# Filler matmuls in the TensorE prologue to keep its clock up, and removal of a semaphore

A Trainium2 kernel in raw Bass, reviewed for correctness before it was run.

## The reference

~~~python
import numpy as np
import jax
import jax.numpy as jnp
def _softmax(x, axis=-1):
    return jax.nn.softmax(x, axis=axis)
def _gelu(x):
    return jax.nn.gelu(x, approximate=True)
def _silu(x):
    return jax.nn.silu(x)
def _sigmoid(x):
    return jax.nn.sigmoid(x)
def _layernorm(x, axis=-1, eps=1e-05):
    m = jnp.mean(x, axis=axis, keepdims=True)
    v = jnp.var(x, axis=axis, keepdims=True)
    return (x - m) / jnp.sqrt(v + eps)
def _scatter_add(tgt, idx, src, axis=0):
    return tgt.at[idx].add(src)
def _segment_sum(src, seg, n):
    return jax.ops.segment_sum(src, seg, n)
kernel_name = 'mk_xattn_ffn_d1_seqx_r8_200a4c'
def setup_inputs(seed: int=0):
    np.random.seed(seed)
    _w = jnp.asarray
    def _rec_inputs():
        import jax
        import jax.numpy as jnp
        _rk = jax.random.key(seed)
        x = -0.0002928 + 1 * jax.random.normal(jax.random.fold_in(_rk, 1), (4, 256, 128), jnp.float32)
        _lenS = 256 - jax.random.randint(jax.random.fold_in(_rk, 7), (4,), 0, max(1, 256 // 4) + 1, jnp.int32)
        _lenS2 = 256 - jax.random.randint(jax.random.fold_in(_rk, 8), (4,), 0, max(1, 256 // 4) + 1, jnp.int32)
        _ctx_1024P = jax.random.normal(jax.random.fold_in(_rk, 11), (4, 16, 128), jnp.float32)
        _ctx_1024c = jax.random.dirichlet(jax.random.fold_in(_rk, 511), 0.3 * jnp.ones((16,), jnp.float32), (4, 256))
        _ctx_1024t = jnp.einsum('bsk,bkd->bsd', _ctx_1024c, _ctx_1024P)
        _ctx_1024t = _ctx_1024t * jax.lax.rsqrt(jnp.mean(jnp.square(_ctx_1024t)) + 1e-12) * 0.953939
        ctx_1024 = -1.39393e-06 + 0.999914 * (_ctx_1024t + 0.3 * jax.random.normal(jax.random.fold_in(_rk, 611), (4, 256, 128), jnp.float32))
        return (x, ctx_1024)
    x, ctx_1024 = _rec_inputs()
    def _L0_xattn_setup():
        import jax, jax.numpy as jnp
        import numpy as np
        N_HEAD = 16
        MAX_SEQ_LEN = 256
        RATIO = 1
        NEG_INF = -jnp.inf
        def make_alibi_bias(n_head: int, max_seq_len: int, ratio: int) -> jnp.ndarray:
            s = jnp.arange(max_seq_len)[None, :] * ratio
            t = jnp.arange(max_seq_len * ratio)[:, None]
            bias = (s - t).astype(jnp.float32)
            bias = jnp.where(bias > 0, NEG_INF, bias)
            m = jnp.cumprod(jnp.full((n_head,), 2.0 ** (-8.0 / n_head), dtype=jnp.float32))
            return bias[None, :, :] * m[:, None, None]
        key = jax.random.key(seed)
        kq, kk, kv = jax.random.split(key, 3)
        B, T, D = (2, 256, 128)
        return {'q': jax.random.normal(kq, (B, T, D), dtype=jnp.float32), 'k': jax.random.normal(kk, (B, T, D), dtype=jnp.float32), 'v': jax.random.normal(kv, (B, T, D), dtype=jnp.float32)}
    _L0_xattn_all = _L0_xattn_setup()
    _L0_xattn_in = {k: v for k, v in _L0_xattn_all.items() if k in ()}
    del _L0_xattn_all
    def _L0_ffn_setup():
        import jax, jax.numpy as jnp
        import numpy as np
        HIDDEN = 128
        FFN = 512
        NUM_EXPERTS = 8
        TOP_K = 2
        BATCH, SEQ = (2, 256)
        key = jax.random.key(seed)
        ks = jax.random.split(key, 6)
        s_h = 1.0 / np.sqrt(HIDDEN)
        s_f = 1.0 / np.sqrt(FFN)
        return {'hidden_states': jax.random.normal(ks[0], (BATCH, SEQ, HIDDEN), jnp.float32), 'gate_w': jax.random.uniform(ks[1], (HIDDEN, NUM_EXPERTS), jnp.float32, -s_h, s_h), 'gate_b': jax.random.uniform(ks[2], (NUM_EXPERTS,), jnp.float32, -s_h, s_h), 'w1': jax.random.uniform(ks[3], (NUM_EXPERTS, HIDDEN, FFN), jnp.float32, -s_h, s_h), 'w3': jax.random.uniform(ks[4], (NUM_EXPERTS, HIDDEN, FFN), jnp.float32, -s_h, s_h), 'w2': jax.random.uniform(ks[5], (NUM_EXPERTS, FFN, HIDDEN), jnp.float32, -s_f, s_f)}
    _L0_ffn_all = _L0_ffn_setup()
    _L0_ffn_in = {k: v for k, v in _L0_ffn_all.items() if k in ('gate_w', 'gate_b', 'w1', 'w3', 'w2')}
    del _L0_ffn_all
    return {'x': x, 'ctx_1024': ctx_1024, 'L0_ffn_gate_w': _L0_ffn_in['gate_w'], 'L0_ffn_gate_b': _L0_ffn_in['gate_b'], 'L0_ffn_w1': _L0_ffn_in['w1'], 'L0_ffn_w3': _L0_ffn_in['w3'], 'L0_ffn_w2': _L0_ffn_in['w2']}
def reference(x, ctx_1024, L0_ffn_gate_w, L0_ffn_gate_b, L0_ffn_w1, L0_ffn_w3, L0_ffn_w2):
    import jax
    import jax.numpy as jnp
    def _L0_xattn_ref(q, k, v):
        import jax, jax.numpy as jnp
        import numpy as np
        N_HEAD = 16
        MAX_SEQ_LEN = 256
        RATIO = 1
        NEG_INF = -jnp.inf
        def make_alibi_bias(n_head: int, max_seq_len: int, ratio: int) -> jnp.ndarray:
            s = jnp.arange(max_seq_len)[None, :] * ratio
            t = jnp.arange(max_seq_len * ratio)[:, None]
            bias = (s - t).astype(jnp.float32)
            bias = jnp.where(bias > 0, NEG_INF, bias)
            m = jnp.cumprod(jnp.full((n_head,), 2.0 ** (-8.0 / n_head), dtype=jnp.float32))
            return bias[None, :, :] * m[:, None, None]
        B, T, D = q.shape
        S = k.shape[1]
        H = N_HEAD
        dh = D // H
        qh = q.reshape(B, T, H, dh).transpose(0, 2, 1, 3)
        kh = k.reshape(B, S, H, dh).transpose(0, 2, 1, 3)
        vh = v.reshape(B, S, H, dh).transpose(0, 2, 1, 3)
        scores = jnp.einsum('bhtd,bhsd->bhts', qh, kh) / jnp.sqrt(jnp.float32(dh))
        bias = make_alibi_bias(H, MAX_SEQ_LEN, RATIO)[:, -T:, -S:]
        attn = jax.nn.softmax(scores + bias[None], axis=-1)
        out = jnp.einsum('bhts,bhsd->bhtd', attn, vh)
        return out.transpose(0, 2, 1, 3).reshape(B, T, D)
    def _L0_ffn_ref(hidden_states, gate_w, gate_b, w1, w3, w2):
        import jax, jax.numpy as jnp
        import numpy as np
        HIDDEN = 128
        FFN = 512
        NUM_EXPERTS = 8
        TOP_K = 2
        BATCH, SEQ = (2, 256)
        B, S, D = hidden_states.shape
        T = B * S
        x = hidden_states.reshape(T, D)
        logits = x @ gate_w + gate_b
        probs = jax.nn.softmax(logits.astype(jnp.float32), axis=-1)
        top_w, top_idx = jax.lax.top_k(probs, TOP_K)
        top_w = top_w / jnp.sum(top_w, axis=-1, keepdims=True)
        combine = jnp.zeros((T, NUM_EXPERTS), jnp.float32)
        combine = combine.at[jnp.arange(T)[:, None], top_idx].set(top_w)
        combine = combine.astype(x.dtype)
        h = jax.nn.silu(jnp.einsum('td,edf->tef', x, w1)) * jnp.einsum('td,edf->tef', x, w3)
        out_e = jnp.einsum('tef,efd->ted', h, w2)
        out = jnp.einsum('ted,te->td', out_e, combine)
        return out.reshape(B, S, D)
    x = x + _L0_xattn_ref(_layernorm(x, axis=-1), ctx_1024, ctx_1024)
    x = x + _L0_ffn_ref(_layernorm(x, axis=-1), L0_ffn_gate_w, L0_ffn_gate_b, L0_ffn_w1, L0_ffn_w3, L0_ffn_w2)
    return x
_drawn_inputs = setup_inputs
def setup_inputs(seed=0):
    import zlib
    import numpy as np
    out = dict(_drawn_inputs(seed))
    spreads = {}
    factors = {'L0_ffn_gate_b': 4.325}
    for name, (base, spread) in spreads.items():
        noise = np.random.default_rng([zlib.crc32(name.encode()), seed]).standard_normal(out[name].shape)
        drawn = base * np.exp(spread * noise) if base else spread * noise
        out[name] = jnp.asarray(drawn.astype(out[name].dtype))
    for name, factor in factors.items():
        out[name] = (out[name] * factor).astype(out[name].dtype)
    return out
~~~

## The kernel before

This version passed the check below.

Parts that the change does not touch are left out, as marked.

~~~python
from contextlib import ExitStack
import numpy as np
import concourse.bass as bass
from concourse import mybir
P = 128
BATCH, SEQ, D = 4, 256, 128
HEADS, HEAD_DIM = 16, 8
EXPERTS, FFN, TOP_K = 8, 512, 2
EPS = 1e-5
TILES = BATCH * SEQ // P
TPB = SEQ // P
GROUPS = HEADS // 4
ROWS = 32
QK_COLS = 3 * HEAD_DIM
MAX_COL = QK_COLS + 4
VCOLS = HEAD_DIM + 1
VHIGH = 4 * VCOLS
VROWS = 2 * VHIGH
HALF = HEADS // 2
SCORE_COLS = SEQ + P
FT = FFN // P
TOKENS = BATCH * SEQ
CHUNK = 512
CHUNKS = TOKENS // CHUNK
UNITS = 2 * CHUNKS * FT
LAG = 4
def constants():
# ... lines 28 to 31 left out
    token = np.arange(SEQ, dtype=np.float32).reshape(TPB, P).T[:, :, None]
    q = np.zeros((P, TPB, HEADS, 8), np.float32)
    k = np.zeros((P, TPB, HEADS, 8), np.float32)
    down = (-token * slope).astype(np.float32)
    q[..., 0], q[..., 1] = high(slope), slope - high(slope)
# ... lines 37 to 44 left out
def build(nc, x, ctx_in, gate_w, gate_b, w1, w3, w2, consts, out, c_dram):
    F32, F32R, BF16 = mybir.dt.float32, mybir.dt.float32r, mybir.dt.bfloat16
    ALU, ACT, AX = mybir.AluOpType, mybir.ActivationFunctionType, mybir.AxisListType
    ds = bass.ds
    with ExitStack() as stack:
        def sb(name, shape, dt=F32):
            return stack.enter_context(nc.sbuf_tensor(name, shape, dt))
        def sem(name):
            return stack.enter_context(nc.semaphore(name))
# ... lines 54 to 56 left out
        q_const = cf[:, 3 * P:3 * P + n_const].rearrange("p (n c) -> p n c", c=8)
        k_const = cf[:, 3 * P + n_const:3 * P + 2 * n_const].rearrange("p (n c) -> p n c", c=8)
        fold = cf[0:VROWS, 3 * P + 2 * n_const:]
        cb = sb("cb", [P, 3, P], BF16)
        x_in = sb("x_in", [P, TILES, D])
        k_in = sb("k_in", [P, TPB, D])
        v_in = sb("v_in", [P, TPB, D])
        gate_sb = sb("gate_sb", [P, EXPERTS])
        bias_sb = sb("bias_sb", [P, EXPERTS])
        w1_sb = sb("w1_sb", [P, EXPERTS * FFN])
        w3_sb = sb("w3_sb", [P, EXPERTS * FFN])
        w2_sb = sb("w2_sb", [P, EXPERTS * FFN])
        bn = sb("bn", [P, TILES, 6])
        stats = sb("stats", [P, TILES * 2])
        veps = sb("veps", [P, TILES])
        power = sb("power", [P, TILES])
        rstd = sb("rstd", [P, TILES])
        q_nat = sb("q_nat", [P, TPB * HEADS, ROWS])
        k_nat = sb("k_nat", [P, TPB * HEADS, ROWS])
        qk_t = sb("qk_t", [P, GROUPS, 2, SEQ], F32R)
        q_max_t = sb("q_max_t", [P, GROUPS, SEQ], F32R)
        neg_max = sb("neg_max", [P, TPB, 4])
        max_nat = sb("max_nat", [P, TPB, 4, ROWS])
        zeros = sb("zeros", [P, TPB * D])
        v_pad = sb("v_pad", [P, TPB * HEADS * VROWS + VROWS], F32R)
        probs = [sb(f"probs{i}", [P, 2, SCORE_COLS]) for i in range(2)]
        p_high = [[sb(f"p_high{i}{h}", [P, 2, SCORE_COLS], F32R) for h in range(2)]
                  for i in range(2)]
        p_low = [[sb(f"p_low{i}{h}", [P, 2, SCORE_COLS], F32R) for h in range(2)]
                 for i in range(2)]
        o_t = sb("o_t", [VROWS, GROUPS, SEQ])
        r_den = sb("r_den", [P, TPB, HALF])
        attn = sb("attn", [P, TPB, HALF, HEAD_DIM])
        x_mid = sb("x_mid", [P, TILES, D])
        x_norm = sb("x_norm", [P, TILES, D])
        xh = sb("xh", [P, TOKENS], F32R)
        xl = sb("xl", [P, TOKENS], F32R)
        gate_hl = sb("gate_hl", [P, 2, EXPERTS], F32R)
        logits = sb("logits", [P, TILES, EXPERTS])
        row = sb("row", [P, TILES])
        prob = sb("prob", [P, TILES, EXPERTS])
        top = sb("top", [P, TILES, 8])
        rest = sb("rest", [P, TILES, EXPERTS])
        comb = sb("comb", [P, EXPERTS, TILES])
        comb_t = sb("comb_t", [P, EXPERTS * TILES])
        comb_all = [sb(f"comb_all{i}", [P, TOKENS]) for i in range(2)]
        wh = [[sb(f"wh{m}_{i}", [P, FFN], F32R) for m in range(3)] for i in range(2)]
        wl = [[sb(f"wl{m}_{i}", [P, FFN], F32R) for m in range(3)] for i in range(2)]
        silu = [sb(f"silu{i}", [P, CHUNK]) for i in range(2)]
        hid = [sb(f"hid{i}", [P, CHUNK]) for i in range(2)]
        hh = [sb(f"hh{i}", [P, CHUNK], F32R) for i in range(4)]
        hl = [sb(f"hl{i}", [P, CHUNK], F32R) for i in range(4)]
        part = [sb(f"part{i}", [P, CHUNK]) for i in range(2)]
        acc = sb("acc", [P, CHUNKS, CHUNK])
        y = x_norm
        banks = stack.enter_context(nc.psum_tensor("banks", [P, 8, 512], F32))
        s1 = banks[:, 0:2]
        s2 = [banks[:, 2:4], banks[:, 4:6]]
        pv = banks[:, 6]
        misc = banks[:, 7]
        g_ps = [banks[:, 0], banks[:, 1]]
        u_ps = [banks[:, 2], banks[:, 3]]
        d_ps = [banks[:, 4], banks[:, 5]]
        k_rows = k_nat[:, :, 0:QK_COLS].rearrange("p n (r c) -> p n r c", c=HEAD_DIM)
        w_sb = (w1_sb, w3_sb, w2_sb)
        first_s1 = ((s1, banks[:, 5:7]), (banks[:, 2:4], s1), (banks[:, 5:7], s1))
        by_sums = pv[:, SEQ:SEQ + TPB * VROWS].rearrange("p (t c) -> p t c", t=TPB)
        in_misc = misc[:, 0:TPB * VROWS].rearrange("p (t c) -> p t c", t=TPB)
        def diagonal(bank):
            return bank.rearrange("p (a b) -> p a b", b=SEQ)[:, :, 0:P]
        const_in = sem("const_in")
        first_in = sem("first_in")
        k_loaded = sem("k_loaded")
        v_loaded = sem("v_loaded")
        rest_in = sem("rest_in")
        gate_in = sem("gate_in")
        w_first_in = sem("w_first_in")
        w_in = sem("w_in")
        comb_out = sem("comb_out")
        comb_in = [sem(f"comb_in{i}") for i in range(2)]
        out_sem = sem("out_sem")
        dve_chain = sem("dve_chain")
        pool_chain = sem("pool_chain")
        masks_ready = sem("masks_ready")
        var_ready = sem("var_ready")
        power_ready = sem("power_ready")
        rstd_ready = sem("rstd_ready")
        q_nat_ready = sem("q_nat_ready")
        k_nat_ready = sem("k_nat_ready")
        v_ready = [sem(f"v_ready{i}") for i in range(2)]
        stacked = sem("stacked")
        stack_kept = sem("stack_kept")
        s1_done = [sem(f"s1_done{i}") for i in range(2)]
        max_done = [sem(f"max_done{i}") for i in range(2)]
        max_split = sem("max_split")
        max_turned = sem("max_turned")
        q_max_ready = sem("q_max_ready")
        s2_done = [sem(f"s2_done{i}") for i in range(2)]
        exp_done = [sem(f"exp_done{i}") for i in range(2)]
        low_done = [sem(f"low_done{i}") for i in range(2)]
        pv_done = [sem(f"pv_done{i}") for i in range(2)]
        pv_kept = sem("pv_kept")
        pv_turned = [sem(f"pv_turned{i}") for i in range(2)]
        attn_done = [sem(f"attn_done{i}") for i in range(2)]
        x_norm_ready = sem("x_norm_ready")
        x_turned = sem("x_turned")
        xh_ready = sem("xh_ready")
        xl_ready = sem("xl_ready")
        gate_ready = sem("gate_ready")
        logits_done = sem("logits_done")
        shifted = sem("shifted")
        gate_exp = sem("gate_exp")
        logits_kept = sem("logits_kept")
        comb_turned = sem("comb_turned")
        k_high = sem("k_high")
        w_first_high = sem("w_first_high")
        w_first = sem("w_first")
        w_high = sem("w_high")
        w_split = [sem(f"w_split{i}") for i in range(2)]
        up_done = sem("up_done")
        silu_done = [sem(f"silu_done{i}") for i in range(2)]
        mul_done = [sem(f"mul_done{i}") for i in range(2)]
        hh_done = [sem(f"hh_done{i}") for i in range(4)]
        hl_done = [sem(f"hl_done{i}") for i in range(4)]
        down_done = [sem(f"down_done{i}") for i in range(4)]
        scaled = [sem(f"scaled{i}") for i in range(2)]
        summed = [sem(f"summed{i}") for i in range(2)]
        y_turned = sem("y_turned")
        y_ready = sem("y_ready")
        def after(n):
            return n + 1
        block = stack.enter_context(nc.Block())
        X_PIECES = ((0, 4), (4, 8))
        FIRST_WEIGHTS = ((0, 0), (0, 1), (0, 2), (1, 0), (1, 1))
        LAST = BATCH - 1
        PAIRS = EXPERTS // 2
        @block.sync
        def _(sp):
            tiled = lambda a: a.rearrange("(n p) d -> p n d", p=P)
            sp.dma_start(x_in[:, 0:TPB], tiled(x)[:, 0:TPB]).then_inc(first_in, 16)
            sp.dma_start(k_in[:], tiled(ctx_in)[:, 0:TPB]).then_inc(k_loaded, 16)
            sp.dma_start(v_in[:], tiled(ctx_in)[:, 0:TPB]).then_inc(v_loaded, 16)
            sp.dma_start(x_in[:, TPB:], tiled(x)[:, TPB:]).then_inc(rest_in, 16)
            sp.dma_start(gate_sb[:], gate_w).then_inc(gate_in, 16)
            sp.dma_start(bias_sb[:], gate_b.partition_broadcast(P)).then_inc(gate_in, 16)
            def load_weights(experts, signal):
                for w_sb_, w in ((w1_sb, w1), (w3_sb, w3)):
                    sp.dma_start(w_sb_[:].rearrange("p (e f) -> p e f", e=EXPERTS)[:, experts],
                                 w.rearrange("e d f -> d e f")[:, experts]).then_inc(signal, 16)
                tiles = slice(experts.start * FT, experts.stop * FT)
                sp.dma_start(w2_sb[:].rearrange("p (n d) -> p n d", d=D)[:, tiles],
                             w2.rearrange("(n p) d -> p n d", p=P)[:, tiles]).then_inc(signal, 16)
            def load_keys(b):
                sp.wait_ge(k_nat_ready, b)
                sp.dma_start(k_in[:], tiled(ctx_in)[:, ds(TPB * b, TPB)]).then_inc(k_loaded, 16)
            def load_values(b):
                sp.wait_ge(v_ready[0], b)
                sp.wait_ge(v_ready[1], b)
                sp.dma_start(v_in[:], tiled(ctx_in)[:, ds(TPB * b, TPB)]).then_inc(v_loaded, 16)
            load_weights(slice(0, 2), w_first_in)
            load_keys(1)
            load_weights(slice(2, EXPERTS), w_in)
            with sp.Fori(1, LAST) as b:
                load_values(b)
                load_keys(b + 1)
            load_values(LAST)
            sp.wait_ge(comb_turned, 1)
            for q in range(P // 32):
                sp.dma_start(c_dram[:, 32 * q:32 * q + 32].rearrange("(c i) j -> i c j", i=32),
                             comb_t[32 * q:32 * q + 32, :].rearrange("i (c j) -> i c j", j=32))\
                    .then_inc(comb_out, 16)
# ... lines 228 to 232 left out
            for i in range(2):
                load_comb(i, i)
            with sp.Fori(1, PAIRS) as pair:
                for i in range(2):
                    for c in range(CHUNKS):
                        sp.wait_ge(scaled[c], after(2 * pair + (i - 1)))
                    load_comb(i, 2 * pair + i)
            flat = tiled(out)
            half = TILES // 2
            for c in range(2):
                sp.wait_ge(y_ready, c + 1)
                sp.dma_start(flat[:, c * half:(c + 1) * half],
                             y[:, c * half:(c + 1) * half]).then_inc(out_sem, 16)
            sp.wait_ge(out_sem, 32)
        @block.tensor
        def _(pe):
            for s in (*pv_done, *pv_turned, up_done, *down_done):
                pe.sem_inc(s, 1)
            def stack_group(g, bank):
                for nat, at in ((q_nat, 0), (k_nat, SEQ)):
                    for t in range(TPB):
                        src = nat[:, t * HEADS + 4 * g:t * HEADS + 4 * g + 4, :]
                        last = nc.tensor.transpose(bank[:, at + t * P:at + (t + 1) * P],
                                                   src.rearrange("p h r -> p (h r)"), ident)
                last.then_inc(stacked, 1)
            def masked(banks_, mask):
                for j in range(2):
                    nc.tensor.matmul(diagonal(banks_[:, j]), cb[:, 0, :],
                                     mask.unsqueeze(1).broadcast_to([P, 2, P]),
                                     start=True, stop=False, skip_group_check=True)
            def rows_of(half, j):
                return slice(ROWS * (2 * half + j), ROWS * (2 * half + j + 1))
            def scores_for_maxima(g, half, s1=s1):
                masked(s1, cb[:, 1, :])
                for j in range(2):
                    q, k = qk_t[rows_of(half, j), g, 0, :], qk_t[rows_of(half, j), g, 1, :]
                    nc.tensor.matmul(s1[:, j, P:P + SEQ], q[:, P:SEQ], k[:, 0:SEQ],
                                     start=False, stop=False, skip_group_check=True)
                for j in range(2):
                    q, k = qk_t[rows_of(half, j), g, 0, :], qk_t[rows_of(half, j), g, 1, :]
                    last = nc.tensor.matmul(s1[:, j, 0:P], q[:, 0:P], k[:, 0:P],
                                            start=False, stop=True, skip_group_check=True)
                last.then_inc(s1_done[half], 1)
            def scores_for_exp(g, half):
                masked(s2[half], cb[:, 2, :])
                for j in range(2):
                    q, k = q_max_t[rows_of(half, j), g, :], qk_t[rows_of(half, j), g, 1, :]
                    nc.tensor.matmul(s2[half][:, j, 0:SEQ], k[:, 0:P], q[:, 0:SEQ],
                                     start=False, stop=False, skip_group_check=True)
                for j in range(2):
                    q, k = q_max_t[rows_of(half, j), g, :], qk_t[rows_of(half, j), g, 1, :]
                    last = nc.tensor.matmul(s2[half][:, j, SEQ:SEQ + P], k[:, P:SEQ], q[:, P:SEQ],
                                            start=False, stop=True, skip_group_check=True)
                last.then_inc(s2_done[half], 1)
            def values(g, half):
                sums = pv[0:VROWS, 0:SEQ]
                for j in range(2):
                    h = 4 * g + 2 * half + j
                    first, final = 2 * half + j == 0, 2 * half + j == 3
                    for t, cols, to in ((0, slice(0, SEQ), sums),
                                        (1, slice(SEQ, SEQ + P), sums[:, P:SEQ])):
                        own = v_pad[:, (t * HEADS + h) * VROWS:(t * HEADS + h + 1) * VROWS]
                        nc.tensor.matmul(to, own, p_high[g % 2][half][:, j, cols],
                                         start=first and t == 0, stop=False,
                                         skip_group_check=True)
                        last = nc.tensor.matmul(to, own, p_low[g % 2][half][:, j, cols],
                                                start=False, stop=final and t == 1,
                                                skip_group_check=True)
                last.then_inc(pv_done[half], 1)
            def turn_max():
                for t in range(TPB):
                    last = nc.tensor.transpose(misc[:, t * P:(t + 1) * P],
                                               max_nat[:, t].rearrange("p h r -> p (h r)"), ident)
                last.then_inc(max_turned, 1)
            def turn_values(grp, to):
                for t in range(TPB):
                    for i in range(2):
                        last = nc.tensor.matmul(to[:, t, i * VHIGH:(i + 1) * VHIGH],
                                                o_t[:, 2 * grp + i, t * P:(t + 1) * P], fold,
                                                start=True, stop=True)
                last.then_inc(pv_turned[grp], 1)
            def turn_x(tiles):
                for i, t in enumerate(tiles):
                    last = nc.tensor.transpose(misc[:, i * P:(i + 1) * P], x_norm[:, t, :], ident)
                last.then_inc(x_turned, 1)
            pe.wait_ge(const_in, 16)
            pe.wait_ge(q_nat_ready, 1)
            pe.wait_ge(k_nat_ready, 1)
            stack_group(0, misc)
            stack_group(1, banks[:, 2])
            pe.wait_ge(masks_ready, 1)
            pe.wait_ge(stack_kept, 1)
            scores_for_maxima(0, 0)
            stack_group(2, banks[:, 3])
            stack_group(3, banks[:, 4])
            scores_for_maxima(0, 1, first_s1[0][1])
            pe.wait_ge(stack_kept, 3)
            scores_for_maxima(1, 0, first_s1[1][0])
            pe.wait_ge(max_done[0], 1)
            scores_for_maxima(1, 1, first_s1[1][1])
            pe.wait_ge(max_split, 1)
            turn_max()
            pe.wait_ge(max_done[1], 1)
            scores_for_maxima(2, 0, first_s1[2][0])
            pe.wait_ge(max_done[0], 2)
            pe.wait_ge(q_max_ready, 1)
            scores_for_exp(0, 0)
            pe.wait_ge(max_done[1], 2)
            scores_for_maxima(2, 1, first_s1[2][1])
            pe.wait_ge(max_split, 2)
            turn_max()
            pe.wait_ge(max_done[0], 3)
            pe.wait_ge(stack_kept, GROUPS)
            scores_for_exp(0, 1)
            def sequence(b, last_one):
                for g in range(GROUPS):
                    n = 4 * b + g
                    more = [not last_one or g + ahead < GROUPS for ahead in range(4)]
                    if more[1]:
                        pe.wait_ge(q_max_ready, n + 2)
                        pe.wait_ge(exp_done[0], after(n + 1))
                        scores_for_exp((g + 1) % GROUPS, 0)
                    if more[1] and not more[3]:
                        pe.wait_ge(exp_done[1], after(n + 1))
                        scores_for_exp((g + 1) % GROUPS, 1)
                    if more[3]:
                        pe.wait_ge(max_done[1], n + 3)
                        pe.wait_ge(stack_kept, n + 4)
                        scores_for_maxima((g + 3) % GROUPS, 0)
                    pe.wait_ge(pv_kept, after(n))
                    if g == 0:
                        pe.wait_ge(attn_done[1], after(b))
                    if g == 2 and not last_one:
                        pe.wait_ge(attn_done[0], after(b + 1))
                    if last_one and g == 2:
                        pe.wait_ge(q_max_ready, GROUPS * BATCH)
                        turn_values(0, in_misc)
                    if g % 2 == 0:
                        pe.wait_ge(v_ready[g // 2], b + 1)
                    pe.wait_ge(low_done[0], n + 1)
                    values(g, 0)
                    if more[2]:
                        pe.wait_ge(max_split, n + 3)
                        pe.wait_ge(stack_kept, GROUPS * BATCH if last_one else n + 4)
                        turn_max()
                    if more[1] and more[3]:
                        pe.wait_ge(exp_done[1], after(n + 1))
                        scores_for_exp((g + 1) % GROUPS, 1)
                    pe.wait_ge(low_done[1], n + 1)
                    values(g, 1)
                    if more[3]:
                        pe.wait_ge(max_done[0], n + 4)
                        scores_for_maxima((g + 3) % GROUPS, 1)
                    if g % 2 and not last_one:
                        pe.wait_ge(pv_kept, after(n + 1))
                        turn_values(g // 2, by_sums)
                    if not last_one:
                        if g == 0:
                            pe.wait_ge(q_nat_ready, b + 2)
                            pe.wait_ge(k_nat_ready, b + 2)
                        pe.wait_ge(q_max_ready, n + 3)
                        stack_group(g, misc)
                    if last_one and g == 2:
                        pe.wait_ge(attn_done[0], after(b + 1))
                        pe.wait_ge(x_norm_ready, 1)
                        turn_x(range(4))
            def gate(tiles):
                for t in tiles:
                    o = pv[:, 2 * t * EXPERTS:2 * (t + 1) * EXPERTS]
                    at = slice(t * P, (t + 1) * P)
                    nc.tensor.matmul(o, xh[:, at], gate_hl[:].rearrange("p a e -> p (a e)"),
                                     start=True, stop=False, skip_group_check=True)
                    last = nc.tensor.matmul(o[:, 0:EXPERTS], xl[:, at], gate_hl[:, 0, :],
                                            start=False, stop=True, skip_group_check=True)
                return last
            def up(k, base, pair):
                i, c, j = k // (CHUNKS * FT) % 2, k // FT % CHUNKS, k % FT
                n = k % UNITS
                turn = base + k // 2
                if c == 0 and j == 0 and k:
                    pe.wait_ge(w_split[i], after(3 * (pair + k // UNITS - 1 + i) + 1))
                xs = slice(c * CHUNK, (c + 1) * CHUNK)
                js = slice(j * P, (j + 1) * P)
                for m, ps in ((0, g_ps[n % 2]), (1, u_ps[n % 2])):
                    if m == 0:
                        pe.wait_ge(silu_done[n % 2], after(turn))
                    else:
                        if c == 0 and j == 0 and k:
                            pe.wait_ge(w_split[i], after(3 * (pair + k // UNITS - 1 + i) + 2))
                        pe.wait_ge(mul_done[n % 2], after(turn))
                    nc.tensor.matmul(ps, wh[i][m][:, js], xh[:, xs], start=True, stop=False)
                    nc.tensor.matmul(ps, wh[i][m][:, js], xl[:, xs], start=False, stop=False)
                    last = nc.tensor.matmul(ps, wl[i][m][:, js], xh[:, xs], start=False, stop=True)
                last.then_inc(up_done, 1)
            def down(k, pair):
                i, c, j = k // (CHUNKS * FT), k // FT % CHUNKS, k % FT
                if j == 0:
# ... lines 430 to 434 left out
                h, l = hh[k % 4][:], hl[k % 4][:]
                nc.tensor.matmul(d_ps[c], wh[i][2][:, js], h, start=j == 0, stop=False)
                nc.tensor.matmul(d_ps[c], wh[i][2][:, js], l, start=False, stop=False)
                nc.tensor.matmul(d_ps[c], wl[i][2][:, js], h, start=False,
                                 stop=j == FT - 1).then_inc(down_done[k % 4], 1)
            def add_turned(c, src, first):
                for t in range(CHUNK // P):
                    last = nc.tensor.matmul(banks[:, 6 + c, t * P:(t + 1) * P],
                                            src[:, t * P:(t + 1) * P], ident,
                                            start=first and t == 0, stop=not first,
                                            skip_group_check=True)
                if not first:
                    last.then_inc(y_turned, 1)
            with pe.Fori(0, LAST) as b:
                sequence(b, False)
            sequence(LAST, True)
            pe.wait_ge(w_first, 2)
            pe.wait_ge(xl_ready, 1)
# ... lines 453 to 472 left out
            for k in range(UNITS):
# ... lines 474 to 476 left out
                if k == UNITS - 3:
                    pe.wait_ge(summed[0], after(EXPERTS - 1))
                    add_turned(0, acc[:, 0, :], True)
                if k == UNITS - 2:
                    pe.wait_ge(summed[1], after(EXPERTS - 1))
                    add_turned(1, acc[:, 1, :], True)
            for c in range(CHUNKS):
                pe.wait_ge(scaled[c], after(EXPERTS))
                add_turned(c, part[c], False)
        @block.scalar
        def _(act):
# ... lines 488 to 495 left out
            nc.scalar.activation(k_nat[:, :, QK_COLS:ROWS], k_const, ACT.Copy)\
                .then_inc(k_high, 1)
            def keep_stack(g, bank, count):
                act.wait_ge(stacked, count)
                nc.scalar.activation(qk_t[:, g].rearrange("p a t -> p (a t)"), bank,
                                     ACT.Copy).then_inc(stack_kept, 1)
            def exponentials(g, half, n):
                act.wait_ge(s2_done[half], n + 1)
                if not (isinstance(n, int) and n == 0):
                    act.wait_ge(low_done[half], n)
                    act.wait_ge(pv_done[half], after(n - 1))
                src = s2[half][:, :, 0:SCORE_COLS]
                nc.scalar.activation(probs[half][:], src, ACT.Exp)
                nc.scalar.activation(p_high[g % 2][half][:], src, ACT.Exp)\
                    .then_inc(exp_done[half], 1)
            for g, bank in enumerate((misc, banks[:, 2], banks[:, 3], banks[:, 4])):
                keep_stack(g, bank, g + 1)
            act.wait_ge(w_first_in, 48)
# ... lines 514 to 555 left out
            with act.Fori(0, LAST) as b:
                sequence(b, False)
            sequence(LAST, True)
            silu_unit(0, 0)
            silu_unit(1, 0)
# ... lines 561 to 581 left out
        def _(pool):
# ... lines 583 to 585 left out
            def link(ins, base=0):
                pool_steps[0] += 1
                ins.then_inc(pool_chain, 1)
                pool.wait_ge(pool_chain, base + pool_steps[0])
            def none(n):
                return zeros[:, 0:n * HEAD_DIM].rearrange("p (n c) -> p n c", c=HEAD_DIM)
            k_src = k_in[:].rearrange("p n (h c) -> p (n h) c", c=HEAD_DIM)
            def low_keys():
# ... lines 594 to 609 left out
            def value_columns(b, grp, base):
                pool.wait_ge(v_loaded, 16 * b + 16)
                for low in (False, True):
                    for t in range(TPB):
                        for i, dst in enumerate(parts(t, grp, low)):
# ... lines 615 to 633 left out
            def low_first(n):
                i, m = FIRST_WEIGHTS[n]
                pool.wait_ge(w_first_high, n + 1)
                nc.gpsimd.tensor_tensor(wl[i][m][:], w_sb[m][:, i * FFN:(i + 1) * FFN],
                                        wh[i][m][:].bitcast(F32), ALU.subtract).then_inc(w_first, 1)
            def inverse_root(tiles, count):
                pool.wait_ge(var_ready, count)
                nc.gpsimd.tensor_tensor(rstd[:, tiles], veps[:, tiles], power[:, tiles], ALU.pow)\
                    .then_inc(rstd_ready, 1)
            nc.gpsimd.memset(power[:], -0.5)
            link(nc.gpsimd.memset(zeros[:], 0.0))
            nc.gpsimd.memset(v_pad[:].bitcast(F32), 0.0).then_inc(pool_chain, 1)
            pool_steps[0] += 1
            inverse_root(slice(0, TPB), 1)
            pool.wait_ge(k_high, 1)
            low_keys()
            pool.wait_ge(pool_chain, 2)
            for t in range(TPB):
                for grp in range(2):
# ... lines 653 to 678 left out
            assert pool_steps[0] == before + 3
            sequence(LAST, True, 0)
            for n in range(3, len(FIRST_WEIGHTS)):
                low_first(n)
            inverse_root(slice(TPB * LAST, TILES), 4)
            def low_unit(k, pair):
                pool.wait_ge(hh_done[k % 4], UNITS // 4 * pair + k // 4 + 1)
                pool.wait_ge(down_done[k % 4], after(UNITS // 4 * pair + k // 4))
                nc.gpsimd.tensor_tensor(hl[k % 4][:], hid[k % 2][:], hh[k % 4][:].bitcast(F32),
                                        ALU.subtract).then_inc(hl_done[k % 4], 1)
            def add_chunk(c, count):
                pool.wait_ge(scaled[c], after(count))
                pool.wait_ge(summed[c], after(count - 1))
                nc.gpsimd.tensor_tensor(acc[:, c, :], acc[:, c, :], part[c][:], ALU.add)\
                    .then_inc(summed[c], 1)
# ... lines 694 to 701 left out
            with pool.Fori(0, PAIRS - 1) as pair:
                experts(pair, False)
            experts(PAIRS - 1, True)
        @block.vector
        def _(dve):
# ... lines 707 to 743 left out
            def queries(b_next, base):
# ... lines 745 to 750 left out
                nc.vector.tensor_tensor(rows[:, :, 2, :].bitcast(F32R), src, rows[:, :, 0, :],
                                        ALU.subtract).then_inc(q_nat_ready, 1)
            def maxima(half, count, s1=s1):
                if half == 0 and not (isinstance(count, int) and count == 1):
                    dve.wait_ge(max_split, count - 1)
                dve.wait_ge(s1_done[half], count)
                hs = slice(2 * half, 2 * half + 2)
                nc.vector.tensor_reduce(neg_max[:, 0, hs], s1[:, :, 0:P], AX.X, ALU.max,
                                        negate=True)
                return nc.vector.tensor_reduce(neg_max[:, 1, hs], s1[:, :, P:P + SEQ], AX.X,
                                               ALU.max, negate=True).then_inc(max_done[half], 1)
            def split_maxima(base, count):
                if not (isinstance(count, int) and count == 1):
                    dve.wait_ge(max_turned, count - 1)
                dve.wait_ge(max_done[0], count)
                dve.wait_ge(max_done[1], count)
                link(nc.vector.tensor_copy(max_nat[:, :, :, MAX_COL].bitcast(F32R), neg_max[:]),
                     base)
                nc.vector.tensor_tensor(max_nat[:, :, :, MAX_COL + 1].bitcast(F32R), neg_max[:],
                                        max_nat[:, :, :, MAX_COL], ALU.subtract)\
                    .then_inc(max_split, 1)
            def place_maxima(g, count):
                dve.wait_ge(max_turned, count)
                dve.wait_ge(stack_kept, count)
                nc.vector.tensor_tensor(q_max_t[:, g, :], misc[:, 0:SEQ],
                                        qk_t[:, g, 0, :].bitcast(F32), ALU.add)\
# ... lines 777 to 808 left out
            x_normalised(range(TPB, TILES))
            def x_mid_normalised(tiles, count):
                dve.wait_ge(rstd_ready, count)
                for t in tiles:
                    last = nc.vector.tensor_scalar(x_norm[:, t, :], x_mid[:, t, :],
# ... lines 814 to 878 left out
            PER = 7
# ... lines 880 to 884 left out
            base = PER * LAST
            link(sequence(LAST, True, PER), base)
            tile_sums(x_mid, range(TPB * LAST, TILES), base)
            moments(range(TPB * LAST, TILES), 1.0, base)
# ... lines 889 to 895 left out
            dve.wait_ge(logits_kept, 1)
            def split_weights(i, m, e, count):
                src = w_sb[m][:, ds(e * FFN, FFN)]
                ins = nc.vector.tensor_copy(wh[i][m][:], src)
                ins.then_inc(w_high, 1)
                dve.wait_ge(w_high, count)
                nc.vector.tensor_tensor(wl[i][m][:], src, wh[i][m][:].bitcast(F32),
                                        ALU.subtract).then_inc(w_split[i], 1)
# ... lines 904 to 937 left out
            def experts(pair, last_one):
                count = 6 * pair
                for k in range(UNITS):
                    if not (last_one and k + LAG + 2 >= UNITS):
                        multiply(k + LAG + 2, pair)
                    if k == 1:
                        dve.wait_ge(down_done[3], after(UNITS // 4 * pair))
                        split_weights(1, 2, 2 * pair + 1, count + 1)
                    if not last_one and k in (5, 6):
                        dve.wait_ge(up_done, after(UNITS * pair + UNITS // 2))
                        split_weights(0, k - 5, 2 * pair + 2, count + k - 3)
                    if not last_one and k == 9:
                        dve.wait_ge(down_done[3], after(UNITS // 4 * pair + UNITS // 8))
                        split_weights(0, 2, 2 * pair + 2, count + 4)
                    if not last_one and k in (12, 13):
                        dve.wait_ge(up_done, after(UNITS * pair + UNITS))
                        split_weights(1, k - 12, 2 * pair + 3, count + k - 7)
                    if k % FT == FT - 1:
                        scale(k, pair)
            dve.wait_ge(w_first_in, 48)
            dve.wait_ge(w_in, 48)
            with dve.Fori(0, PAIRS - 1) as pair:
                experts(pair, False)
            experts(PAIRS - 1, True)
            half = TILES // 2
            for c in range(CHUNKS):
                dve.wait_ge(y_turned, c + 1)
                nc.vector.tensor_tensor(
                    y[:, c * half:(c + 1) * half, :].rearrange("p t d -> p (t d)"),
                    banks[:, 6 + c, :],
                    x_mid[:, c * half:(c + 1) * half, :].rearrange("p t d -> p (t d)"),
                    ALU.add).then_inc(y_ready, 1)
_INS = ["x", "ctx_1024", "L0_ffn_gate_w", "L0_ffn_gate_b", "L0_ffn_w1", "L0_ffn_w3", "L0_ffn_w2"]
def kernel(**inputs):
# ... lines 972 to 979 left out
    args = [nc.dram_tensor(name, a.shape, mybir.dt.from_np(a.dtype), kind="ExternalInput").ap()
            for name, a in arrays.items()]
    out = nc.dram_tensor("out", (TOKENS, D), mybir.dt.float32, kind="ExternalOutput").ap()
    c_dram = nc.dram_tensor("c_dram", (EXPERTS * TILES, P), mybir.dt.float32, kind="Internal").ap()
# ... lines 984 to 987 left out
~~~

## The change

The TensorE clock is halved until the array has been busy for a few microseconds, and it drops back after idle stretches. The change issues 48 dummy bf16 matmuls on a zeroed buffer while the first loads are still arriving. It adds short runs of 4 to 8 more in the prologue, where TensorE would otherwise idle waiting for maxima. The products go to the columns of PSUM bank 0 that the score layout leaves unused, `banks[:, 0, SCORE_COLS:]`. The `power_ready` semaphore is dropped as unneeded.

~~~diff
--- before.py
+++ after.py
@@ -138,9 +138,8 @@
         dve_chain = sem("dve_chain")
         pool_chain = sem("pool_chain")
         masks_ready = sem("masks_ready")
         var_ready = sem("var_ready")
-        power_ready = sem("power_ready")
         rstd_ready = sem("rstd_ready")
         q_nat_ready = sem("q_nat_ready")
         k_nat_ready = sem("k_nat_ready")
         v_ready = [sem(f"v_ready{i}") for i in range(2)]
@@ -314,8 +313,15 @@
             def turn_x(tiles):
                 for i, t in enumerate(tiles):
                     last = nc.tensor.transpose(misc[:, i * P:(i + 1) * P], x_norm[:, t, :], ident)
                 last.then_inc(x_turned, 1)
+            def keep_clock(count):
+                for _ in range(count):
+                    nc.tensor.matmul(banks[:, 0, SCORE_COLS:], zeros_b, zeros_b,
+                                     start=True, stop=True, skip_group_check=True)
+            zeros_b = zeros[:, 0:P // 2].bitcast(BF16)
+            pe.wait_ge(pool_chain, 1)
+            keep_clock(48)
             pe.wait_ge(const_in, 16)
             pe.wait_ge(q_nat_ready, 1)
             pe.wait_ge(k_nat_ready, 1)
             stack_group(0, misc)
@@ -329,19 +335,23 @@
             pe.wait_ge(stack_kept, 3)
             scores_for_maxima(1, 0, first_s1[1][0])
             pe.wait_ge(max_done[0], 1)
             scores_for_maxima(1, 1, first_s1[1][1])
+            keep_clock(8)
             pe.wait_ge(max_split, 1)
             turn_max()
             pe.wait_ge(max_done[1], 1)
             scores_for_maxima(2, 0, first_s1[2][0])
+            keep_clock(6)
             pe.wait_ge(max_done[0], 2)
             pe.wait_ge(q_max_ready, 1)
             scores_for_exp(0, 0)
+            keep_clock(4)
             pe.wait_ge(max_done[1], 2)
             scores_for_maxima(2, 1, first_s1[2][1])
             pe.wait_ge(max_split, 2)
             turn_max()
+            keep_clock(8)
             pe.wait_ge(max_done[0], 3)
             pe.wait_ge(stack_kept, GROUPS)
             scores_for_exp(0, 1)
             def sequence(b, last_one):
~~~

## The check

The check is the build for the chip, then a run in the instruction-level simulator with its race detector on. The run must end, and the outputs must be finite and agree with the reference within bounds. The ways it can end:

A. it passes
B. a data race: two accesses to the same memory (SBUF, PSUM or DRAM) that nothing orders, a PSUM bank conflict among them
C. a semaphore race: a wait that different increments can meet, or an increment or clear that is not ordered with a wait and can change what the wait sees
D. deadlock or hang: instructions wait on each other for ever, whether the build finds the cycle, the simulator stops, or the run times out
E. NaN or inf turns up in an output or on the way
F. wrong values: finite, but they differ from the reference by more than the check allows
G. a read of memory that was never written or still holds another tile's data, or an access out of bounds
H. the build refuses the kernel: no space, an operand or instruction that the hardware rules do not allow, or a check of the builder such as low-precision accumulation
I. the chip stops the program with an error

## The review, before the run

**Bank 0 (highest risk).** `keep_clock` writes `banks[:, 0, SCORE_COLS:]`, which is columns 384 to 511 of bank 0 on all 128 partitions. `s1 = banks[:, 0:2]` also lives in bank 0, and its scores fill columns 0 to 383. No bytes overlap. However, the Trainium skill's PSUM page says that a TensorE write and a VectorE read of the same bank and quadrant collide even at disjoint columns. The ordering therefore has to hold per bank.

VectorE reads bank 0 in `maxima`, through two `tensor_reduce` calls on `s1`. In the prologue three score blocks sit there: (0,0), (1,1) and (2,1). The `first_s1` table gives the placement.

- `keep_clock(48)` runs before any score, and at that point nothing else uses bank 0. The early `keep_stack` reads are on banks 7, 2, 3 and 4. Safe.
- The first `keep_clock(8)` directly follows `scores_for_maxima(1, 1, first_s1[1][1])`. The last matmul of that block raises `s1_done[1]` to 2, which lets VectorE read banks 0 and 1. The eight filler matmuls come after that increment. No wait stands between them and the read.
- `keep_clock(6)` follows the scores of (2,0). The waits passed by then are `max_split` 1, `max_done[0]` 1 and `max_done[1]` 1. The read of (1,1) is announced by `max_done[1]` reaching 2, which has not been waited for.
- `keep_clock(4)` follows `scores_for_exp(0, 0)`. It still precedes `pe.wait_ge(max_done[1], 2)`.
- The last `keep_clock(8)` follows the scores of (2,1) in `s1` and the second `turn_max`. The read of that block ends with `max_done[1]` at 3. TensorE first waits for that value in `sequence`, before its next real write to `s1`.

Four of the five runs are thus unordered against a VectorE read of the same bank. Overlap in time is likely too. Six to eight cold 128-column matmuls take roughly 0.6 to 0.9 µs, and the two reductions cover 256 and 512 elements per partition.

The older code keeps the stricter, bank-wide rule. `values` uses columns 0 to 255 of `pv`, and `by_sums` starts at column 256. Even so, `pe.wait_ge(attn_done[0], after(b + 1))` stands before `values` at g == 2, although the columns of `by_sums` are only rewritten at g == 3. The last trip moves to `in_misc`. The filler breaks that discipline.

**Written-bits.** Each filler uses `start=True`, which clears the bits of bank 0. No accumulation group is open there at any of the five places. Each later score block restarts with `masked(..., start=True)`. The data VectorE reads are not cleared. Safe.

**`zeros`.** Pool writes it with `link(nc.gpsimd.memset(zeros[:], 0.0))`, the first visible increment of `pool_chain`. Pool waits for 1 before issuing the `v_pad` memset, which makes the second. `pe.wait_ge(pool_chain, 1)` is therefore met by the right increment. The visible later uses of `zeros` are reads through `none`. Safe.

**Shapes and dtypes.** `zeros[:, 0:P // 2].bitcast(BF16)` turns 64 fp32 columns into 128 bf16 columns. Stationary, moving and output are then all 128 by 128, within one bank. The other visible bitcasts keep the element size, so this narrowing one carries a small build risk.

**`power_ready`.** No shown line uses it. `power` is written and read on Pool.

**Deadlock.** The only new wait is on `pool_chain`, and Pool reaches its first link without needing TensorE. No increments were added, so all other counts are unchanged.

**Numerics.** The filler results are never read. `g_ps[0]` later overwrites the whole of bank 0 with `start=True`.

**Least trust.** The runs after the scores of (1,1) and (2,1), which write into the bank just handed to VectorE. The kernel passes only if the check compares bytes and not banks.

Chances: A 21%, B 70%, C 1%, D 1%, E 1%, F 1%, G 1%, H 3%, I 1%.
Forecast: B.

## The result

The version failed with a data race.

~~~text
PsumBankConflict: PSUM bank conflict (core 0): DVE READ(banks) and the earlier PE WRITE(banks) both use PSUM bank 0, partitions 0-31, and nothing orders them: the earlier instruction is PE instruction #110 and engine DVE is only synchronized with PE instructions through #98. Two engines may not access one 2048-byte PSUM bank within the same 32-partition quadrant at the same time, reads included and whether or not their bytes overlap (here partitions 0-127 on PE and 0-127 on DVE): the bank is one single-ported RAM per partition and the hardware does not arbitrate. On trn2 the NEFF runs to completion and NRT reports TRAINIUM_NC_ERROR_TYPE_PSUM_COLLISION (NRT_EXEC_COMPLETED_WITH_ERR, code 1004), a colliding read can return corrupted data and a colliding Activation or DVE write is mostly dropped; measured for every pairing of a PE write, an Activation read or write and a DVE read or write in one block, clean across quadrants and across banks. Order the two with a semaphore wait, or put them on different banks. (neuron-cc's scheduler fences such pairs, in a pass concourse does not run; Tile serializes the accesses to each PSUM bank.)
Prior Instruction I-263 :  PE Matmult out=[dt.float32@banks_set+384:[[4096, 128], [1, 128]]] in=[dt.bfloat16@zeros_set:[[512, 128], [1, 128]], dt.bfloat16@zeros_set:[[512, 128], [1, 128]]] start_tensor_calc=True stop_tensor_calc=True tile_size=(128, 128) tile_position=(0, 0) 
Current Instruction I-2020 : DVE TensorReduce wait:S[s1_done1]>=2 out=[dt.float32@neg_max_set+2:[[8, 128], [1, 2]]] in=[dt.float32@banks_set:[[4096, 128], [512, 2], [1, 128]]] op=AluOpType.max axis=AxisListType.X negate=True 
~~~

## The repair

A later version passed the same check. Against the failing version:

~~~diff
--- before.py
+++ after.py
@@ -310,19 +310,19 @@
                                                 o_t[:, 2 * grp + i, t * P:(t + 1) * P], fold,
                                                 start=True, stop=True)
                 last.then_inc(pv_turned[grp], 1)
             def turn_x(tiles):
                 for i, t in enumerate(tiles):
                     last = nc.tensor.transpose(misc[:, i * P:(i + 1) * P], x_norm[:, t, :], ident)
                 last.then_inc(x_turned, 1)
             def keep_clock(count):
                 for _ in range(count):
-                    nc.tensor.matmul(banks[:, 0, SCORE_COLS:], zeros_b, zeros_b,
+                    nc.tensor.matmul(banks[:, 4, SCORE_COLS:], zeros_b, zeros_b,
                                      start=True, stop=True, skip_group_check=True)
             zeros_b = zeros[:, 0:P // 2].bitcast(BF16)
             pe.wait_ge(pool_chain, 1)
             keep_clock(48)
             pe.wait_ge(const_in, 16)
             pe.wait_ge(q_nat_ready, 1)
             pe.wait_ge(k_nat_ready, 1)
             stack_group(0, misc)
             stack_group(1, banks[:, 2])
@@ -330,35 +330,35 @@
             pe.wait_ge(stack_kept, 1)
             scores_for_maxima(0, 0)
             stack_group(2, banks[:, 3])
             stack_group(3, banks[:, 4])
             scores_for_maxima(0, 1, first_s1[0][1])
             pe.wait_ge(stack_kept, 3)
             scores_for_maxima(1, 0, first_s1[1][0])
             pe.wait_ge(max_done[0], 1)
             scores_for_maxima(1, 1, first_s1[1][1])
+            pe.wait_ge(stack_kept, GROUPS)
             keep_clock(8)
             pe.wait_ge(max_split, 1)
             turn_max()
             pe.wait_ge(max_done[1], 1)
             scores_for_maxima(2, 0, first_s1[2][0])
             keep_clock(6)
             pe.wait_ge(max_done[0], 2)
             pe.wait_ge(q_max_ready, 1)
             scores_for_exp(0, 0)
             keep_clock(4)
             pe.wait_ge(max_done[1], 2)
             scores_for_maxima(2, 1, first_s1[2][1])
             pe.wait_ge(max_split, 2)
             turn_max()
             keep_clock(8)
             pe.wait_ge(max_done[0], 3)
-            pe.wait_ge(stack_kept, GROUPS)
             scores_for_exp(0, 1)
             def sequence(b, last_one):
                 for g in range(GROUPS):
                     n = 4 * b + g
                     more = [not last_one or g + ahead < GROUPS for ahead in range(4)]
                     if more[1]:
                         pe.wait_ge(q_max_ready, n + 2)
                         pe.wait_ge(exp_done[0], after(n + 1))
                         scores_for_exp((g + 1) % GROUPS, 0)
~~~

## Which parts matter

Each of these was run through the same check:

- only the part of the repair at lines 319 to 319 (from `nc.tensor.matmul(banks[:, 0, SCORE_COLS:], zeros_b, zeros_b,`) of the failing version: failed with a data race ("PsumBankConflict: PSUM bank conflict (core 0): PE WRITE(banks) and the earlier Activation READ(banks) both use PSUM bank 4, partitions 0-31, and nothing orders them: the earlier instruction is Activation instruction #8 and engine PE is only synchronized with Activation instructions through #7. Two engines may not access one 2048-byte PSUM bank within the same 32-partition quadrant at the same time, reads included and whether or not their bytes overlap (here partitions 0-127 on Activation and 0-127 on PE): the bank is one single-ported RAM per partition a")
- only the part of the repair at lines 339 to 339 (from `keep_clock(8)`) of the failing version: failed with a data race, as before
- only the part of the repair at lines 355 to 355 (from `pe.wait_ge(stack_kept, GROUPS)`) of the failing version: failed with a data race, as before
- the repair without its part at lines 319 to 319 (from `nc.tensor.matmul(banks[:, 0, SCORE_COLS:], zeros_b, zeros_b,`) of the failing version: failed with a data race, as before
- the repair without its part at lines 339 to 339 (from `keep_clock(8)`) of the failing version: failed with a data race ("PsumBankConflict: PSUM bank conflict (core 0): PE WRITE(banks) and the earlier Activation READ(banks) both use PSUM bank 4, partitions 0-31, and nothing orders them: the earlier instruction is Activation instruction #8 and engine PE is only synchronized with Activation instructions through #7. Two engines may not access one 2048-byte PSUM bank within the same 32-partition quadrant at the same time, reads included and whether or not their bytes overlap (here partitions 0-127 on Activation and 0-127 on PE): the bank is one single-ported RAM per partition a")
- the repair without its part at lines 355 to 355 (from `pe.wait_ge(stack_kept, GROUPS)`) of the failing version: passed the check

## Why

**The fault.** The filler writes `nc.tensor.matmul(banks[:, 0, SCORE_COLS:], zeros_b, zeros_b,`, which is columns 384 to 511 of bank 0. `s1 = banks[:, 0:2]` keeps scores in columns 0 to 383 of the same bank. The bytes are disjoint, but the bank is shared.

The reader in the message can be identified. It waits for `S[s1_done1]>=2`, writes `neg_max_set+2`, so `hs` is `slice(2, 4)`, and reads 128 columns in each of two banks from offset 0. That is the first `tensor_reduce` of `maxima` for block (1,1), which `first_s1[1][1]` puts in `s1`.

**The order of events.**
1. `scores_for_maxima(1, 1, first_s1[1][1])` ends with `last.then_inc(s1_done[half], 1)`, which frees VectorE to read banks 0 and 1.
2. TensorE runs 8 fillers and `turn_max()`, waits for `max_done[1]` at 1, issues the scores of (2,0) and goes on into `keep_clock(6)`. It has not yet waited for `max_done[1]` at 2.
3. Counting TensorE's matmuls and transposes alone from 1, the scores of (1,1) end at #88, the first 8 fillers are #89 to #96, `turn_max` ends at #98, the scores of (2,0) end at #104 and the next 6 fillers are #105 to #110. The tool's "only synchronized with PE instructions through #98" thus fits the `max_turned` increment of `turn_max`, which `place_maxima` waits for, and I-263, #110, is the last of the 6. Nothing orders those 6 against the read.

TensorE first waits for the end of this read at `pe.wait_ge(max_done[1], 2)`. The runs of 6 and 4 fillers come before that wait. The last run of 8 comes before the wait for `max_done[1]` at 3, and no shown line orders it against the read of (2,1). No run reports the 4 or the last 8 separately.

**What removes it.** Two lines are needed.

- `banks[:, 4, SCORE_COLS:]` moves the filler to a bank that no `first_s1` entry uses: they cover 0:2, 2:4 and 5:7. Without this line the repair fails as before.
- `pe.wait_ge(stack_kept, GROUPS)` before the first `keep_clock(8)`. Bank 4 holds `stack_group(3, banks[:, 4])` until ScalarE copies it out in `keep_stack`, which raises `stack_kept` to 4. With the bank change alone, the check reports a TensorE write against an Activation read of bank 4. The filler's columns 384 to 511 also hold part of group 3's transposed keys, so without the wait the filler could zero them before they are copied. The reported run had the read first.

Deleting the old `pe.wait_ge(stack_kept, GROUPS)` before `scores_for_exp(0, 1)` has nothing to do with the fault. The repair without that deletion passed, and the deletion alone failed as before. The earlier wait already covers that place.

This is a cure and not a silenced check. From the new wait until `scores_for_exp(0, 1)`, nothing shown other than TensorE touches bank 4. The first 48 fillers precede `stack_group(3, ...)` on the same engine. `masked(..., start=True)` restarts bank 4 before the exponent scores are added.

The removal of `power_ready` is also unrelated: the repair leaves it removed and passes.

**Not settled.** VectorE's own order is left out of the listing; that `place_maxima` for group 0 precedes this read is inferred from #98. The first run of 8 cannot hold #110: the read waits for `s1_done[1]` at 2, so the scores of (1,1) end at #98 or earlier, and the eight fillers directly behind them at #106 or earlier. The effect of the earlier wait on speed is not shown.

## On a chip

It can fail there: the tool message and the Trainium skill's PSUM page both say that a TensorE write overlapping a VectorE read in one bank and quadrant raises a collision, even at disjoint columns. The run then ends with status 1004 and the read can return wrong data, here the score maxima. Whether the two overlap in time on a given run is not shown, but TensorE issues the runs of 6 and 4 without waiting for the read to end.

## The review in hindsight

The forecast was right, and the review named the pair that the tool reported. The deciding step was to apply the rule by bank instead of by byte. After noting "No bytes overlap", the review went on to "The ordering therefore has to hold per bank." It then placed the later filler runs against the `max_done` value that TensorE had waited for at that point, and found of the run of 6 that "The read of (1,1) is announced by `max_done[1]` reaching 2, which has not been waited for."

The 21% left for a pass rested on the check comparing bytes and not banks. Existing waits such as the one for `attn_done[0]` already pointed to bank-wide care, as the review itself observed. One step does not fit the result: the review counted the run of 8 after (1,1) as unordered and gave it the least trust, but by the instruction numbers VectorE was already synchronized past that run, through #98.

## What to carry to other kernels

When a change adds PSUM writes whose results nobody reads, treat them as full users of the bank: unused columns do not make a bank free while another engine reads it. For each added write, list the other engines' accesses to that bank and find the wait that orders each one; an increment just before the write releases a reader and by itself orders nothing after it. When moving such a write to another bank, repeat the list there: here the move alone only exchanged a VectorE conflict for a ScalarE one.
